# A change to a kernel

A Trainium2 kernel in raw Bass. Each change is traced through the code before it is run; then its result is given, and at the end why.

## The kernel

This version passes the check below. Parts that the changes do not touch are left out, as marked.

~~~python
from contextlib import ExitStack
import numpy as np
import concourse.bass as bass
from concourse import mybir
F32 = mybir.dt.float32
BF16 = mybir.dt.bfloat16
I32 = mybir.dt.int32
ALU = mybir.AluOpType
ACT = mybir.ActivationFunctionType
AX = mybir.AxisListType
P = 128
D = 256
HEADS, DH = 8, 32
NREL = 8
EPS = 1e-5
SLOPE = 0.2
CUTS = 0.04, 0.12, 0.27, 0.52
U = 16
REC = 8
PLACE = 7
# ... lines 21 to 26 stand in the diff
        self.n, self.size, self.rounds = n, size, n // size
    def at(self, i, u, back=0):
        q, s = divmod(u - back, self.size)
        j = i + q
        if isinstance(j, int) and not 0 <= self.size * j + s < self.n:
            return None
        return j, s
    def count(self, t, back=0):
        c = self.size * t[0] + t[1] + 1 - back
        return None if isinstance(c, int) and c <= 0 else c
    def run(self, eng, step, lag=0):
        for u in range(self.size):
            step(0, u)
        with eng.Fori(1, self.rounds - 1) as i:
            for u in range(self.size):
                step(i, u)
        for u in range(self.size):
            step(self.rounds - 1, u)
        for u in range(lag):
            step(self.rounds, u)
def peeled(eng, n, body):
    body(0)
    with eng.Fori(1, n) as i:
        body(i)
def wait_count(eng, sem, count):
    if count is not None and not (isinstance(count, int) and count <= 0):
        eng.wait_ge(sem, count)
class Places:
    def __init__(self, eng, values, ring, back, max_val):
        self.eng, self.values, self.ring, self.back, self.max_val = eng, values, ring, back, max_val
    def load(self, i):
        there = [(u, t) for u in range(self.ring.size) if (t := self.ring.at(i, u, self.back)) is not None]
        first, n = self.ring.count(there[0][1]) - 1, len(there)
        _, held = self.eng.bass.values_load_multi_w_load_instructions(
            self.values[0:1, bass.ds(first, n)], engines=[self.eng.engine], min_val=0, max_val=self.max_val,
            skip_runtime_bounds_check_because="the lists hold at most NB buckets' places, and offsets up to EP - P")
        self.held = {u: v for (u, _), v in zip(there, held)}
    def of(self, u):
        return self.held[u]
class Gate:
    def __init__(self, eng, semaphore):
        self.eng, self.semaphore = eng, semaphore
    def step(self):
        self.eng.sem_inc(self.semaphore, 1)
class Shapes:
    def __init__(self, n_nodes, n_edges):
        self.N, self.E = n_nodes, n_edges
        self.NB = -(-n_nodes // P)
        self.LAST = n_nodes - (self.NB - 1) * P
        cols = -(-n_edges // P)
        self.COLS = -(-cols // U) * U
        self.EP = P * self.COLS
        tiles = (n_edges + self.NB * (P - 1)) // P
        self.NT = -(-tiles // U) * U
        self.ND = -(-self.NB // 4) * 4
        assert n_edges > (P - 1) * self.COLS
        self.NOWHERE = float(P * (self.NB + 3))
def constants(nc, c, ctx):
    sh = c.sh
    sb = lambda name, shape, dt: ctx.enter_context(nc.sbuf_tensor(name, shape, dt))
    c.iota = sb("iota", [P, P], F32)
    c.iota_bf = sb("iota_bf", [P, P], BF16)
# ... lines 89 to 94 stand in the diff
    c.nbias = sb("nbias", [P, sh.NB], F32)
    with ExitStack() as st:
        sem = lambda name: nc.alloc_semaphore(name)
        made = sem("made")
        block = st.enter_context(nc.Block())
        @block.gpsimd
        def _(pool):
            nc.gpsimd.iota(c.iota[:, :], pattern=[[1, P]], base=0, channel_multiplier=0,
                           allow_small_or_imprecise_dtypes=True)
            nc.gpsimd.iota(c.iota_bf[:, :], pattern=[[1, P]], base=0, channel_multiplier=0,
                           allow_small_or_imprecise_dtypes=True)
# ... lines 106 to 115 stand in the diff
class Edges:
    def __init__(self, nc, c, kind, ctx):
        sh = c.sh
# ... lines 119 to 127 stand in the diff
    sh = c.sh
# ... lines 129 to 138 stand in the diff
        src_i, dst_i = sb("src_i", [P, COLS], I32), sb("dst_i", [P, COLS], I32)
        third = sb("third", [P, COLS * 3] if by_dst else [P, COLS], F32 if by_dst else I32)
# ... lines 141 to 194 stand in the diff
            nc.gpsimd.affine_select(out=before[:, :], in_=before[:, :], compare_op=ALU.is_gt, fill=0.0,
                                    base=0, pattern=[[1, P]], channel_multiplier=-1)
            nc.gpsimd.affine_select(out=upto[:, :], in_=upto[:, :], compare_op=ALU.is_ge, fill=0.0,
                                    base=0, pattern=[[1, P]], channel_multiplier=-1).then_inc(tri, 1)
            scatter.run(pool)
        @block.vector
        def _(dve):
            chained = [0]
            def link(instruction):
# ... lines 204 to 231 stand in the diff
                of3 = lambda ap: ap[:, :].rearrange("p (n k) -> p n k", k=3)
                link(nc.vector.tensor_copy(part(0), of3(third)))
                link(nc.vector.tensor_tensor(of3(rest), of3(third), part(0), ALU.subtract))
                link(nc.vector.tensor_copy(part(1), of3(rest)))
                link(nc.vector.tensor_tensor(of3(rest), of3(rest), part(1), ALU.subtract))
                nc.vector.tensor_copy(part(2), of3(rest)).then_inc(recorded, 1)
                nc.vector.tensor_tensor(mask[:, :], dst_i[:, :], next_i[:, :], ALU.is_gt).then_inc(compared, 1)
                dve.wait_ge(compared, 1)
                nc.vector.tensor_reduce(falls[:, :], mask[:, :], AX.X, ALU.add).then_inc(compared, 1)
            else:
# ... lines 242 to 254 stand in the diff
            link(nc.vector.tensor_copy(nt[0:NB, :], nt_i[0:NB, :]))
# ... lines 256 to 356 stand in the diff
        self.gate = Gate(nc.gpsimd, c.passed["pool"])
        if end > first:
            self.staged = nc.alloc_semaphore(f"staged_{edges.kind}_{first}")
            self.left = [nc.alloc_semaphore(f"left{h}_{edges.kind}_{first}") for h in range(2)]
    def run(self, pool):
        if self.end <= self.first:
            return
        nc, edges, half = self.nc, self.edges, U // 2
        def a_round(i):
            for h in range(2):
                column = U * (self.first + i) + half * h
                if not (isinstance(i, int) and i == 0):
                    pool.wait_ge(self.left[h], 16 * half * i)
                    self.gate.step()
                nc.gpsimd.tensor_copy(edges.stage_rec[:, h, :, :], edges.rec[:, bass.ds(column, half), :]).then_inc(self.staged, 1)
                pool.wait_ge(self.staged, 2 * i + h + 1)
                self.gate.step()
                for k in range(half):
                    nc.gpsimd.indirect_dma_start(
                        edges.to, bass.IndirectOffsetOnAxis(edges.stage_rec[:, h, k, PLACE:PLACE + 1].bitcast(I32), 0),
                        edges.stage_rec[:, h, k, :], None).then_inc(self.left[h], 16)
# ... lines 378 to 384 left out
def scatter_stage(nc, c, edges, first, end):
    with nc.Block() as block:
        scatter = Scatter(nc, c, edges, first, end)
        @block.gpsimd
        def _(pool):
            scatter.run(pool)
def edge_pass(nc, c, kind, table, width, index_word, mode):
    sh = c.sh
    NT = sh.NT
    base_f, place_i, off_i = c.tiles[kind]
    rec_d = c.rec_dst if kind == "dst" else c.rec_src
    ring = Ring(NT, U)
    lag = 9 if mode == "edge_mlp" else 8
    nm = f"{mode}_{index_word}_{kind}"
    cols = {"plain": D + 1, "edge_mlp": D, "attend": AW, "max": 0}[mode]
    with ExitStack() as st:
        sb = lambda name, shape, dt: st.enter_context(nc.sbuf_tensor(f"{name}_{nm}", shape, dt))
        pt = lambda name, shape=(P, 512): st.enter_context(nc.psum_tensor(f"{name}_{nm}", list(shape), F32))
        sem = lambda name: nc.alloc_semaphore(f"{name}_{nm}")
        rec = sb("recs", [P, U, REC], F32)
# ... lines 405 to 411 left out
        hots, sums, added, start = sem("hots"), sem("sums"), sem("added"), sem("start")
        cleared = sem("cleared")
        if mode == "edge_mlp":
# ... lines 415 to 423 left out
            spreads, w_split, w_laid, padded = sem("spreads"), sem("w_split"), sem("w_laid"), sem("padded")
# ... lines 425 to 457 left out
        block = st.enter_context(nc.Block())
        @block.sync
        def _(sp):
            if mode == "edge_mlp":
                sp.dma_start(w1b[:, :], c.w1t_in[D:D + 3, :]).then_inc(w_in, 16)
                sp.wait_ge(padded, 2)
# ... lines 464 to 470 left out
            offs = Places(nc.sync, off_i, ring, 0, sh.EP - P)
            def step(i, u):
# ... lines 473 to 483 left out
                sp.dma_start(rec[:, u, :], rec_d[bass.ds(off, P), :]).then_inc(rec_in[u], 16)
# ... lines 485 to 488 left out
        def _(pool):
            if mode == "edge_mlp":
                nc.gpsimd.memset(w27[:, :], 0.0).then_inc(padded, 1)
                nc.gpsimd.memset(spread[:, :, :, :], 0.0).then_inc(padded, 1)
# ... lines 493 to 508 left out
        def _(dve):
# ... lines 510 to 527 left out
            def add(i, u, back):
# ... lines 529 to 537 left out
                wait_count(dve, added, ring.count(t, 1))
                if mode == "max":
# ... lines 540 to 543 left out
                    here = c.top[:, :, :].rearrange("p b h -> p (b h)")[:, bass.ds(place, HEADS)]
                    nc.vector.tensor_tensor(here, here, top[:, k, :], ALU.max).then_inc(added, 1)
                else:
                    here = c.acc[:, :, :].rearrange("p b w -> p (b w)")[:, bass.ds(place, cols)]
                    nc.vector.tensor_tensor(here, here, psS[t[1] % banks][:, 0:cols], ALU.add).then_inc(added, 1)
            def begin(i, u):
# ... lines 550 to 554 left out
                nc.vector.tensor_tensor(rel[:, u // 4 % 2, :], rec[:, u:u + 4, 1],
                                        base_f[:, bass.ds(ring.count(t) - 1, 4)], ALU.subtract).then_inc(rels, 1)
            def one_hot(i, u):
# ... lines 558 to 561 left out
                iota = c.iota_bf if mode == "max" else c.iota
                nc.vector.tensor_tensor(hot[:, u:u + 4, :], iota[:, :].unsqueeze(1).to_broadcast([P, 4, P]),
                                        rel[:, u // 4 % 2, :].unsqueeze(2).to_broadcast([P, 4, P]), ALU.is_equal).then_inc(hots, 1)
            if mode == "plain":
                def step(i, u):
                    begin(i, u)
                    add(i, u, lag)
                    one_hot(i, u)
            elif mode == "edge_mlp":
                def step(i, u):
                    begin(i, u)
                    if (t := ring.at(i, u, 4)) is not None:
                        dve.wait_ge(row_in[t[1]], 16 * (t[0] + 1))
                        dve.wait_ge(edged, fours(t))
                        wait_count(dve, msgs, ring.count(t, 4))
                        nc.vector.tensor_tensor(pre[:, t[1] % 4, :], got[:, t[1], 0:D],
                                                psE[t[1] % 4][:, 0:D], ALU.add).then_inc(pres, 1)
                    add(i, u, lag)
                    one_hot(i, u)
            elif mode == "attend":
                def step(i, u):
# ... lines 583 to 586 left out
                    if scores is not None:
# ... lines 588 to 593 left out
                        nc.vector.tensor_tensor(z[:, k, :, :], n[:, :, 0:HEADS], got[:, scores[1] - 1:scores[1] + 1, D:AW],
                                                ALU.add).then_inc(zchain, 1)
                    if (t := ring.at(i, u, 10)) is not None:
                        dve.wait_ge(ws, pair(t) + 1)
                        nc.vector.tensor_tensor(
                            msg[:, t[1] % 8, 0:D].rearrange("p (h d) -> p h d", d=DH),
                            got[:, t[1], 0:D].rearrange("p (h d) -> p h d", d=DH),
                            msg[:, t[1] % 8, D:AW].unsqueeze(2).to_broadcast([P, HEADS, DH]), ALU.mult).then_inc(msgs, 1)
# ... lines 602 to 630 left out
        def _(act):
            if mode == "edge_mlp":
                act.wait_ge(padded, 2)
                def step(i, u):
                    if (t := ring.at(i, u)) is not None and u % 4 == 0:
# ... lines 636 to 638 left out
                        parts = rec[:, u:u + 4, :].bitcast(BF16)[:, :, 4:13]
# ... lines 640 to 653 left out
                def step(i, u):
                    if (t := ring.at(i, u, 7)) is not None and t[1] % 2:
                        act.wait_ge(zchain, 3 * pair(t) + 3)
                        wait_count(act, sums, ring.count(t, 8))
                        m = t[1] % 8
                        nc.scalar.activation(msg[:, m - 1:m + 1, D:AW], z[:, t[1] // 2 % 2, :, :], ACT.Exp).then_inc(ws, 1)
                    if (t := ring.at(i, u)) is not None:
                        act.wait_ge(turned, ring.count(t))
                        wait_count(act, nodes, ring.count(t, 4))
                        nc.scalar.copy(hotT[:, u % 4, :], psF[u % 2][:, 0:P]).then_inc(hotTs, 1)
                ring.run(act, step, lag=7)
            elif mode == "max":
                def step(i, u):
                    if (t := ring.at(i, u, 3)) is not None:
                        k = t[1] % 4
                        act.wait_ge(row_in[t[1]], 16 * (t[0] + 1))
                        wait_count(act, sums, ring.count(t, 4))
                        for h in range(HEADS // 2, HEADS):
                            last = nc.scalar.activation(diag[:, k, h, :], c.ident_bf[:, :], ACT.Copy, scale=got[:, t[1], h:h + 1])
                        last.then_inc(diag_a, 1)
                ring.run(act, step, lag=3)
        @block.tensor
        def _(pe):
# ... lines 677 to 687 left out
                def step(i, u):
                    gather_sum(i, u, 0, lambda t: got[:, t[1], 0:cols],
                               lambda t: [(row_in[t[1]], 16 * (t[0] + 1)), (hots, fours(t))])
# ... lines 691 to 729 left out
            else:
                def step(i, u):
                    if (t := ring.at(i, u, 4)) is not None:
                        k = t[1] % 4
                        ps = psM[k]
# ... lines 735 to 748 left out
        last = nc.vector.bn_stats(stats[:, u, :], c.x[:, bass.ds(G * i + u, 1), :].rearrange("p a d -> p (a d)"))
# ... lines 750 to 753 left out
        last = nc.vector.bn_aggr(moments[:, u, :], stats[:, u, :])
# ... lines 755 to 759 left out
def norm_ends(nc, c, dve, roots):
    begun, rooted, ended = roots
# ... lines 762 to 766 left out
def norm_roots(nc, c, act, roots):
    begun, rooted, ended = roots
# ... lines 769 to 772 left out
def stats_stage(nc, c, edges, first, end):
    sh = c.sh
    ring = Ring(sh.NB, 7)
    nm = "stats"
    with ExitStack() as st:
        sb = lambda name, shape, dt=F32: st.enter_context(nc.sbuf_tensor(f"{name}_{nm}", shape, dt))
        stats, moments = sb("stats", [P, 7, 6]), sb("moments", [P, 7, 2])
        stated = nc.alloc_semaphore(f"stated_{nm}")
        roots = [nc.alloc_semaphore(f"{x}_{nm}") for x in ("begun", "rooted", "ended")]
        scatter = Scatter(nc, c, edges, first, end)
        block = st.enter_context(nc.Block())
        @block.gpsimd
        def _(pool):
            scatter.run(pool)
        @block.vector
        def _(dve):
            gate = Gate(dve, c.passed["dve"])
            def a_round(i):
                norm_steps(nc, c, dve, gate, ring, i, (stats, moments), stated)
            peeled(dve, ring.rounds, a_round)
            norm_ends(nc, c, dve, roots)
        @block.scalar
        def _(act):
            norm_roots(nc, c, act, roots)
def table_stage(nc, c, layer, edges, first, end):
    sh = c.sh
    G = 7
    ring = Ring(sh.NB, G)
# ... lines 801 to 803 left out
    NBK = len(blocks)
    with ExitStack() as st:
        sb = lambda name, shape, dt=F32: st.enter_context(nc.sbuf_tensor(f"{name}_{nm}", shape, dt))
        pt = lambda name: st.enter_context(nc.psum_tensor(f"{name}_{nm}", [P, 512], F32))
        sem = lambda name: nc.alloc_semaphore(f"{name}_{nm}")
# ... lines 809 to 813 left out
        bias = sb("bias", [P, D])
        psT = [pt("psT0"), pt("psT1")]
        psO = [pt(f"psO{k}") for k in range(4)]
        w_in, hs, turned, hTs, made, outs = [sem(x) for x in ("w_in", "hs", "turned", "hTs", "made", "outs")]
        left = [sem(f"left{s}") for s in range(SL)]
        scatter = Scatter(nc, c, edges, first, end)
        block = st.enter_context(nc.Block())
        @block.gpsimd
        def _(pool):
            scatter.run(pool)
# ... lines 824 to 826 left out
        def _(sp):
# ... lines 828 to 834 left out
            def step(i, u):
                t = ring.at(i, u)
                T = ring.count(t) - 1
# ... lines 838 to 840 left out
                if layer == 1:
                    to = c.xtab.rearrange("(r n) d -> n r d", r=NREL)[bass.ds(P * T, rows), :, :]
# ... lines 843 to 857 left out
        def _(act):
            def step(i, u):
                if (t := ring.at(i, u)) is not None:
                    T = ring.count(t) - 1
                    wait_count(act, turned, ring.count(t, G))
                    nc.scalar.activation(h[:, u, :], c.x[:, bass.ds(T, 1), :].rearrange("p a d -> p (a d)"), ACT.Relu,
                                         bias=c.nbias[:, bass.ds(T, 1)], scale=c.rstd[:, bass.ds(T, 1)]).then_inc(hs, 1)
                if (t := ring.at(i, u, 2)) is not None:
                    act.wait_ge(turned, ring.count(t))
                    wait_count(act, made, ring.count(t, G - 2))
                    nc.scalar.copy(hT[:, t[1], :], psT[t[1] % 2][:, 0:D]).then_inc(hTs, 1)
            ring.run(act, step, lag=2)
        @block.vector
        def _(dve):
            def step(i, u):
# ... lines 873 to 876 left out
                for b, (a, z) in enumerate(blocks):
                    dve.wait_ge(made, NBK * (ring.count(t) - 1) + b + 1)
                    ps = psO[(NBK * u + b) % 4][:, 0:z - a]
# ... lines 880 to 887 left out
        def _(pe):
            pe.wait_ge(w_in, 16 * {0: 2, 1: NREL}[layer])
            def step(i, u):
# ... lines 891 to 896 left out
                if (t := ring.at(i, u, 1)) is not None:
                    pe.wait_ge(hTs, ring.count(t))
                    for b, (a, z) in enumerate(blocks):
                        n = NBK * (ring.count(t) - 1) + b
                        back = 4 if NBK * t[1] + b >= 4 else (4 if (NBK * G) % 4 == 0 else (NBK * t[1] + b) + 1)
# ... lines 902 to 908 left out
def sage_update(nc, c, edges, first, end):
    sh = c.sh
    G = 7
    ring = Ring(sh.NB, G)
    with ExitStack() as st:
        sb = lambda name, shape, dt=F32: st.enter_context(nc.sbuf_tensor(f"{name}_sage", shape, dt))
        pt = lambda name: st.enter_context(nc.psum_tensor(f"{name}_sage", [P, 512], F32))
        sem = lambda name: nc.alloc_semaphore(f"{name}_sage")
# ... lines 917 to 922 left out
        psT = [pt("psT0"), pt("psT1")]
        psO = [pt("psO0"), pt("psO1")]
        w_in, hns, turned, turned_back, made, rs, sqs, step_, stated = [sem(x) for x in (
            "w_in", "hns", "turned", "turned_back", "made", "rs", "sqs", "step_", "stated")]
        rooted = sem("rooted")
        roots = [sem(x) for x in ("begun", "rooted_all", "ended")]
        scatter = Scatter(nc, c, edges, first, end)
        block = st.enter_context(nc.Block())
        @block.gpsimd
        def _(pool):
            scatter.run(pool)
        @block.sync
        def _(sp):
            sp.dma_start(w[:, :, :], c.w2t_in.rearrange("(k p) n -> p k n", p=P)).then_inc(w_in, 16)
            sp.wait_ge(w_in, 16)
        @block.scalar
        def _(act):
            def step(i, u):
                if (t := ring.at(i, u)) is not None:
                    T = ring.count(t) - 1
# ... lines 943 to 1001 left out
def rgcn_update(nc, c):
    sh = c.sh
    G = 7
    ring = Ring(sh.NB, G)
    R = ring.rounds
    width = D + 2 * HEADS
    with ExitStack() as st:
        sb = lambda name, shape, dt=F32: st.enter_context(nc.sbuf_tensor(f"{name}_rgcn", shape, dt))
        pt = lambda name: st.enter_context(nc.psum_tensor(f"{name}_rgcn", [P, 512], F32))
        sem = lambda name: nc.alloc_semaphore(f"{name}_rgcn")
        flat = lambda ap: ap.rearrange("p a d -> p (a d)")
        bias = sb("bias", [P, D])
# ... lines 1014 to 1017 left out
        deg, pos = sb("deg", [P, sh.NB]), sb("pos", [P, sh.NB])
        stats, moments = sb("stats", [P, G, 6]), sb("moments", [P, G, 2])
        scl, shift = sb("scl", [P, G]), sb("shift", [P, G])
        psT = [pt("psT0"), pt("psT1")]
        psO = [pt(f"psO{k}") for k in range(4)]
        b_in, degs, deg_root, t1s, t2s, xs, stated = [sem(x) for x in ("b_in", "degs", "deg_root", "t1s", "t2s", "xs", "stated")]
        w_in, w_made, begun, rooted, scaled, normed = [sem(x) for x in ("w_in", "w_made", "begun", "rooted", "scaled", "normed")]
        hs, turned, hTs, made, outs, noted = [sem(x) for x in ("hs", "turned", "hTs", "made", "outs", "noted")]
        left = [sem(f"left{s}") for s in range(G)]
        block = st.enter_context(nc.Block())
# ... lines 1028 to 1046 left out
        def _(pool):
            pool.wait_ge(b_in, 16)
            def a_round(i):
                for s in range(G):
                    wait_count(pool, t2s, G * i)
                    nc.gpsimd.tensor_tensor(t1[:, s, :], flat(c.acc[:, bass.ds(G * i + s, 1), 0:D]), bias[:, :],
                                            ALU.add).then_inc(t1s, 1)
            peeled(pool, R, a_round)
# ... lines 1055 to 1174 left out
    sh = c.sh
    with ExitStack() as st:
        sb = lambda name, shape, dt=F32: st.enter_context(nc.sbuf_tensor(f"{name}_range", shape, dt))
        sem = lambda name: nc.alloc_semaphore(f"{name}_range")
# ... lines 1179 to 1181 left out
        tops, alls, chain = sem("tops"), sem("alls"), sem("chain")
        block = st.enter_context(nc.Block())
        by_head = c.node[:, 0:sh.NB, 0:HEADS].rearrange("p b h -> p h b")
        @block.gpsimd
        def _(pool):
            pool.wait_ge(tops, 3)
            nc.gpsimd.partition_all_reduce(every[:, :], most[:, :], P, bass.bass_isa.ReduceOp.max).then_inc(alls, 1)
# ... lines 1189 to 1203 left out
    sh = c.sh
    with ExitStack() as st:
        sb = lambda name, shape, dt=F32: st.enter_context(nc.sbuf_tensor(f"{name}_guard", shape, dt))
        m, z = sb("m", [P, sh.NB, HEADS]), sb("z", [P, sh.NB, HEADS])
        most, every, low = sb("most", [P, 1]), sb("every", [P, 1]), sb("low", [P, 1])
        chain, zs, mosts, alls = [nc.alloc_semaphore(f"{x}_guard") for x in ("chain", "zs", "mosts", "alls")]
        block = st.enter_context(nc.Block())
# ... lines 1211 to 1213 left out
        def _(pool):
            pool.wait_ge(mosts, 1)
            nc.gpsimd.partition_all_reduce(every[:, :], most[:, :], P, bass.bass_isa.ReduceOp.max).then_inc(alls, 1)
# ... lines 1217 to 1219 left out
            def link(instruction):
                n[0] += 1
                instruction.then_inc(chain, 1)
                dve.wait_ge(chain, n[0])
# ... lines 1224 to 1238 left out
        def _(act):
            act.wait_ge(zs, 1)
            nc.scalar.activation(c.own[:, :, :], z[:, :, :], ACT.Exp)
def attention_update(nc, c):
    sh = c.sh
    G = 7
    ring = Ring(sh.NB, G)
    N = sh.N
    with ExitStack() as st:
        sb = lambda name, shape, dt=F32: st.enter_context(nc.sbuf_tensor(f"{name}_gat", shape, dt))
        pt = lambda name: st.enter_context(nc.psum_tensor(f"{name}_gat", [P, 512], F32))
        sem = lambda name: nc.alloc_semaphore(f"{name}_gat")
# ... lines 1251 to 1253 left out
        bias, gamma, beta = sb("bias", [P, D]), sb("gamma", [P, D]), sb("beta", [P, D])
        mean, scale = sb("mean", [P, D]), sb("scale", [P, D])
# ... lines 1256 to 1258 left out
        par_in, rowed, chain, summed, centred, squared, varied, hs, xs, stated, freed = [sem(x) for x in (
            "par_in", "rowed", "chain", "summed", "centred", "squared", "varied", "hs", "xs", "stated", "freed")]
        zeroed, varied_rows = sem("zeroed"), sem("varied_rows")
        hb_s, xh_s, begun, rooted, shifted, outs = [sem(x) for x in ("hb_s", "xh_s", "begun", "rooted", "shifted", "outs")]
# ... lines 1263 to 1267 left out
        block = st.enter_context(nc.Block())
# ... lines 1269 to 1276 left out
            def step(i, u):
                t = ring.at(i, u)
                T = ring.count(t) - 1
                rows = sh.LAST if isinstance(T, int) and T == sh.NB - 1 else P
                wait_count(sp, freed, ring.count(t, G))
                sp.dma_start(own_row[0:rows, u, :], c.gtab[bass.ds(P * T, rows), :]).then_inc(own_in[u], 16)
# ... lines 1283 to 1413 left out
                def step(i, u):
                    t = ring.at(i, u)
                    T = ring.count(t) - 1
                    rows = sh.LAST if isinstance(T, int) and T == sh.NB - 1 else P
                    ready(t)
                    last = nc.tensor.matmul(ps[:, 0:D], c.ones[0:rows, :], rows_of(T, u, rows),
                                            start=isinstance(T, int) and T == 0, stop=isinstance(T, int) and T == sh.NB - 1,
                                            skip_group_check=True)
                    if each is not None:
                        last.then_inc(each, 1)
# ... lines 1424 to 1431 left out
    sh = c.sh
    G = 7
    ring = Ring(sh.NB, G)
    with ExitStack() as st:
        sb = lambda name, shape, dt=F32: st.enter_context(nc.sbuf_tensor(f"{name}_gcn", shape, dt))
        pt = lambda name: st.enter_context(nc.psum_tensor(f"{name}_gcn", [P, 512], F32))
        sem = lambda name: nc.alloc_semaphore(f"{name}_gcn")
        w, bias = sb("w", [P, 2, D]), sb("bias", [P, D])
        a, aT = sb("a", [P, G, D]), sb("aT", [P, G, D])
        y, z = sb("y", [P, G, D]), sb("z", [P, G, D])
        psT = [pt("psT0"), pt("psT1")]
        psO = [pt("psO0"), pt("psO1")]
        w_in, scaled, turned, aTs, made, ys, zs, outs = [sem(x) for x in (
            "w_in", "scaled", "turned", "aTs", "made", "ys", "zs", "outs")]
        left = [sem(f"left{s}") for s in range(G)]
        block = st.enter_context(nc.Block())
# ... lines 1448 to 1452 left out
            def step(i, u):
                t = ring.at(i, u)
                T = ring.count(t) - 1
                rows = sh.LAST if isinstance(T, int) and T == sh.NB - 1 else P
                sp.wait_ge(outs, ring.count(t))
                sp.dma_start(c.out[bass.ds(P * T, rows), :], z[0:rows, u, :]).then_inc(left[u], 16)
# ... lines 1459 to 1463 left out
        def _(act):
            def step(i, u):
                if (t := ring.at(i, u)) is not None:
                    T = ring.count(t) - 1
                    wait_count(act, turned, ring.count(t, G))
                    nc.scalar.activation(a[:, u, :], flat(c.acc[:, bass.ds(T, 1), 0:D]), ACT.Copy,
                                         scale=c.dinv[:, bass.ds(T, 1)]).then_inc(scaled, 1)
                if (t := ring.at(i, u, 2)) is not None:
                    act.wait_ge(turned, ring.count(t))
                    wait_count(act, made, ring.count(t, G - 2))
                    nc.scalar.copy(aT[:, t[1], :], psT[t[1] % 2][:, 0:D]).then_inc(aTs, 1)
            ring.run(act, step, lag=2)
# ... lines 1476 to 1513 left out
        self.sh = sh
# ... lines 1515 to 1519 left out
    sh = Shapes(x_in.shape[0], src_in.shape[0])
    c = Core(sh)
    c.x_in, c.src_in, c.dst_in, c.attr_in, c.type_in = x_in, src_in, dst_in, attr_in, type_in
# ... lines 1523 to 1531 left out
        sb = lambda name, shape, dt=F32: ctx.enter_context(nc.sbuf_tensor(name, shape, dt))
        c.tiles = {k: (sb(f"base_{k}", [P, sh.NT]), sb(f"place_{k}", [1, sh.NT], I32), sb(f"off_{k}", [1, sh.NT], I32))
                   for k in ("dst", "src")}
        c.node_i = sb("node_i", [1, sh.NT], I32)
        c.unsorted, c.wide = sb("unsorted", [1, 1], I32), sb("wide", [1, 1], I32)
        c.passed = {e: ctx.enter_context(nc.semaphore(f"passed_{e}")) for e in ("sp", "dve", "pool")}
# ... lines 1538 to 1560 left out
        c.own = sb("own", [P, sh.NB, HEADS])
# ... lines 1562 to 1591 left out
~~~

## The check

Each version is built for the chip and then run in the instruction-level simulator with its race detector on. The run must end, and the outputs must be finite and agree with the reference within bounds. A version can fail by a data race, a semaphore race, a deadlock, NaN or inf, wrong values, a read of memory that it has not written, or a refusal by the build. The simulator fills memory that was never written with NaN and refuses most reads of bytes that still belong to an earlier tile.

## Change 1, to the kernel above

~~~diff
--- before.py
+++ after.py
@@ -21,6 +21,7 @@
 AW = D + HEADS
 BIG = 1e30
 SPAN = 60.0
+AWAY = 131072.0
 class Ring:
     def __init__(self, n, size):
         assert n % size == 0 and n // size >= 3
@@ -89,6 +90,9 @@
     c.ident = sb("ident", [P, P], F32)
     c.ident_bf = sb("ident_bf", [P, P], BF16)
     c.ones = sb("ones", [P, P], F32)
+    c.row_of = sb("row_of", [P, 2 * sh.NB], BF16)
+    c.digit_of = sb("digit_of", [P, sh.NB], BF16)
+    c.rank_of = sb("rank_of", [P, P], BF16)
     c.x = sb("x_sb", [P, sh.NB, D], F32)
     c.stat = sb("stat", [P, sh.NB, 2], F32)
     c.rstd = sb("rstd", [P, sh.NB], F32)
@@ -106,10 +110,23 @@
             nc.gpsimd.memset(c.ones[:, :], 1.0).then_inc(made, 1)
             nc.gpsimd.memset(c.ident[:, :], 0.0).then_inc(made, 1)
             nc.gpsimd.memset(c.ident_bf[:, :], 0.0).then_inc(made, 1)
-            pool.wait_ge(made, 3)
+            nc.gpsimd.memset(c.row_of[:, :], 0.0).then_inc(made, 1)
+            nc.gpsimd.memset(c.digit_of[:, :], 0.0).then_inc(made, 1)
+            nc.gpsimd.memset(c.rank_of[:, :], 1.0).then_inc(made, 1)
+            pool.wait_ge(made, 6)
             for m in (c.ident, c.ident_bf):
                 nc.gpsimd.affine_select(out=m[:, :], in_=m[:, :], compare_op=ALU.not_equal, fill=1.0,
                                         base=0, pattern=[[-1, P]], channel_multiplier=1)
+            nc.gpsimd.memset(c.row_of[:, sh.NB - 1:sh.NB], 1.0)
+            nc.gpsimd.affine_select(out=c.digit_of[:, :], in_=c.digit_of[:, :], compare_op=ALU.not_equal, fill=1.0,
+                                    base=0, pattern=[[-1, sh.NB]], channel_multiplier=1).then_inc(made, 1)
+            nc.gpsimd.affine_select(out=c.rank_of[:, :], in_=c.rank_of[:, :], compare_op=ALU.is_ge, fill=0.0,
+                                    base=0, pattern=[[1, P]], channel_multiplier=-1).then_inc(made, 1)
+            pool.wait_ge(made, 8)
+            nc.gpsimd.affine_select(out=c.digit_of[:, :], in_=c.digit_of[:, :], compare_op=ALU.not_equal, fill=1.0,
+                                    base=-64, pattern=[[-1, sh.NB]], channel_multiplier=1)
+            nc.gpsimd.affine_select(out=c.rank_of[:, :], in_=c.rank_of[:, :], compare_op=ALU.not_equal, fill=AWAY,
+                                    base=0, pattern=[[1, P]], channel_multiplier=-1)
         @block.vector
         def _(dve):
             nc.vector.memset(c.x[:, sh.NB - 1, :], 0.0)
@@ -119,9 +136,8 @@
         sb = lambda name, shape, dt=F32: ctx.enter_context(nc.sbuf_tensor(f"{name}_{kind}", shape, dt))
         self.kind = kind
         self.rec = sb("rec", [P, sh.COLS, REC])
-        self.key = sb("key", [P, sh.COLS])
-        self.offs = sb("offs", [P, sh.ND])
-        self.digits = sb("digits", [P, sh.ND])
+        self.key = sb("key", [P, sh.COLS], BF16)
+        self.begins = sb("begins", [P, sh.COLS], BF16)
         self.stage_rec = sb("stage_rec", [P, 2, U // 2, REC])
         self.to = c.rec_dst if kind == "dst" else c.rec_src
 def list_stage(nc, c, edges, other=None, first=0, end=0):
@@ -129,10 +145,9 @@
     NB, ND, COLS, NT = sh.NB, sh.ND, sh.COLS, sh.NT
     kind = edges.kind
     by_dst = kind == "dst"
-    rec, key, offs, digits = edges.rec, edges.key, edges.offs, edges.digits
+    rec, key, begins = edges.rec, edges.key, edges.begins
     base_f, place_i, off_i = c.tiles[kind]
     own = sh.E - (P - 1) * COLS
-    counts_ring = Ring(ND, 4)
     with ExitStack() as st:
         sb = lambda name, shape, dt=F32: st.enter_context(nc.sbuf_tensor(f"{name}_{kind}", shape, dt))
         sem = lambda name: nc.alloc_semaphore(f"{name}_{kind}")
@@ -141,54 +156,62 @@
         next_i = sb("next_i", [P, COLS], I32) if by_dst else None
         rest = sb("rest", [P, COLS * 3]) if by_dst else None
         key_i, mask = sb("key_i", [P, COLS], I32), sb("mask", [P, COLS])
-        key_bf, same = sb("key_bf", [P, COLS], BF16), sb("same", [P, 4, COLS], BF16)
-        allone = sb("allone", [P, ND])
+        same = sb("same", [P, 4, COLS], BF16)
+        allone, incl, whole = sb("allone", [P, COLS]), sb("incl", [P, COLS]), sb("whole", [P, COLS])
         falls = sb("falls", [P, 1])
-        counts, tot, incl = sb("counts", [P, ND]), sb("tot", [P, ND]), sb("incl", [P, ND])
         before = sb("before", [P, P])
         upto = sb("upto", [P, P])
         nb, nt_i, nt, over = sb("nb", [P, 1]), sb("nt_i", [P, 1], I32), sb("nt", [P, 1]), sb("over", [P, 1])
+        starts = sb("starts", [P, 1])
         past, tile_no = sb("past", [P, NT]), sb("tile_no", [P, NT])
         off_f = sb("off_f", [P, NT])
-        ps = [st.enter_context(nc.psum_tensor(f"ps{k}_{kind}", [P, 512], F32)) for k in range(8)]
-        loaded, zeroed, tri = sem("loaded"), sem("zeroed"), sem("tri")
-        counted, totals, tiled = sem("counted"), sem("totals"), sem("tiled")
+        psT = st.enter_context(nc.psum_tensor(f"psT_{kind}", [P, 1024], F32))
+        ps = [st.enter_context(nc.psum_tensor(f"ps{k}_{kind}", [P, 512], F32)) for k in range(6)]
+        key_in, rest_in, zeroed, tri = sem("key_in"), sem("rest_in"), sem("zeroed"), sem("tri")
+        masked, counted, ranked, tiled = sem("masked"), sem("counted"), sem("ranked"), sem("tiled")
         prefixed, listed, summed, compared, fallen = [sem(x) for x in ("prefixed", "listed", "summed", "compared", "fallen")]
-        chain, recorded, written, x_in = sem("chain"), sem("recorded"), sem("written"), sem("x_in")
+        chain, recorded, written, x_in, begun = sem("chain"), sem("recorded"), sem("written"), sem("x_in"), sem("begun")
         scatter = Scatter(nc, c, other, first, end)
         block = st.enter_context(nc.Block())
         halves = ((0, 512), (512, NT)) if NT > 512 else ((0, NT),)
-        loads = 3 * 2 + (2 if by_dst else 0)
+        col_halves = ((0, 512), (512, COLS)) if COLS > 512 else ((0, COLS),)
+        MANY = (P - 1) // 16 * 16
+        def load(eng, to, of, w, ahead, landed):
+            for p, q in ((0, MANY), (MANY, P - 1)):
+                eng.dma_start(to[p:q, :], of[p * COLS * w + ahead:q * COLS * w + ahead].rearrange("(p n) -> p n", p=q - p)
+                              ).then_inc(landed, 16)
+            full = (P - 1) * COLS * w
+            eng.dma_start(to[P - 1:P, 0:own * w - ahead], of[full + ahead:full + own * w].rearrange("(p n) -> p n", p=1)
+                          ).then_inc(landed, 16)
         @block.sync
         def _(sp):
             sp.wait_ge(zeroed, 2)
-            parts = [(src_i, c.src_in, 1, 0), (dst_i, c.dst_in, 1, 0),
-                     (third, c.attr_in if by_dst else c.type_in, 3 if by_dst else 1, 0)]
+            load(sp, *((dst_i, c.dst_in) if by_dst else (src_i, c.src_in)), 1, 0, key_in)
             if by_dst:
-                parts.append((next_i, c.dst_in, 1, 1))
-            for to, of, w, ahead in parts:
-                full = (P - 1) * COLS * w
-                sp.dma_start(to[0:P - 1, :], of[ahead:full + ahead].rearrange("(p n) -> p n", p=P - 1)).then_inc(loaded, 16)
-                sp.dma_start(to[P - 1:P, 0:own * w - ahead], of[full + ahead:full + own * w].rearrange("(p n) -> p n", p=1)
-                             ).then_inc(loaded, 16)
-            if not by_dst:
+                load(sp, next_i, c.dst_in, 1, 1, rest_in)
+            else:
                 full = (sh.NB - 1) * P
                 sp.dma_start(c.x[:, 0:sh.NB - 1, :],
                              c.x_in[0:full, :].rearrange("(i p) d -> p i d", p=P)).then_inc(x_in, 16)
                 sp.dma_start(c.x[0:sh.LAST, sh.NB - 1, :], c.x_in[full:sh.N, :]).then_inc(x_in, 16)
                 sp.wait_ge(x_in, 32)
-            sp.wait_ge(loaded, 16 * loads)
+            sp.wait_ge(key_in, 48)
             if by_dst:
                 sp.wait_ge(recorded, 1)
                 sp.dma_start(edges.to.rearrange("(p n) w -> p (n w)", p=P), rec[:, :, :].rearrange("p n w -> p (n w)")).then_inc(written, 16)
                 sp.wait_ge(written, 16)
+        @block.scalar
+        def _(act):
+            act.wait_ge(zeroed, 2)
+            load(act, *((src_i, c.src_in) if by_dst else (dst_i, c.dst_in)), 1, 0, rest_in)
+            load(act, third, c.attr_in if by_dst else c.type_in, 3 if by_dst else 1, 0, rest_in)
+            act.wait_ge(rest_in, 48 * (3 if by_dst else 2))
         @block.gpsimd
         def _(pool):
             nc.gpsimd.memset(third[:, :], 0.0 if by_dst else 0).then_inc(zeroed, 1)
-            nc.gpsimd.iota(digits[:, :], pattern=[[1, ND]], base=0, channel_multiplier=0,
-                           allow_small_or_imprecise_dtypes=True)
             nc.gpsimd.iota(tile_no[:, :], pattern=[[1, NT]], base=0, channel_multiplier=0,
                            allow_small_or_imprecise_dtypes=True)
+            nc.gpsimd.memset(begins[:, :], 0.0).then_inc(begun, 1)
             nc.gpsimd.memset(before[:, :], 1.0)
             nc.gpsimd.memset(upto[:, :], 1.0).then_inc(tri, 1)
             pool.wait_ge(tri, 1)
@@ -204,28 +227,22 @@
                 chained[0] += 1
                 instruction.then_inc(chain, 1)
                 dve.wait_ge(chain, chained[0])
-            nc.vector.memset(allone[:, :], 1.0)
             nc.vector.memset(src_i[:, :], 0 if by_dst else int(sh.NOWHERE))
             if by_dst:
                 nc.vector.memset(next_i[:, :], int(sh.NOWHERE))
             nc.vector.memset(dst_i[:, :], int(sh.NOWHERE) if by_dst else 0).then_inc(zeroed, 1)
+            nc.vector.memset(allone[:, :], 1.0)
             link(nc.vector.memset(rec[:, :, :], 0.0))
-            dve.wait_ge(loaded, 16 * loads)
+            dve.wait_ge(key_in, 48)
             node_i = dst_i if by_dst else src_i
             rec_i = rec[:, :, :].bitcast(I32)
             link(nc.vector.tensor_single_scalar(key_i[:, :], node_i[:, :], 7, ALU.arith_shift_right))
+            link(nc.vector.tensor_copy(key[:, :], key_i[:, :]))
+            for d in range(NB):
+                wait_count(dve, counted, d - 3)
+                nc.vector.tensor_scalar(same[:, d % 4, :], key[:, :], float(d), None, ALU.is_equal).then_inc(masked, 1)
             nc.vector.tensor_copy(rec[:, :, 1], node_i[:, :])
-            nc.vector.tensor_copy(key_bf[:, :], key_i[:, :])
-            link(nc.vector.tensor_copy(key[:, :], key_i[:, :]))
-            dve.wait_ge(tri, 2)
-            def count(i, u):
-                t = counts_ring.at(i, u)
-                wait_count(dve, counted, counts_ring.count(t, 4))
-                d = counts_ring.count(t) - 1
-                nc.vector.tensor_scalar(same[:, u, :], key_bf[:, :], digits[:, bass.ds(d, 1)], None, ALU.is_equal,
-                                        ALU.add, accum_out=counts[:, bass.ds(d, 1)]).then_inc(counted, 1)
-            counts_ring.run(dve, count)
-            dve.wait_ge(counted, ND)
+            dve.wait_ge(rest_in, 48 * (3 if by_dst else 2))
             if by_dst:
                 nc.vector.tensor_copy(rec_i[:, :, 0], src_i[:, :])
                 part = lambda k: rec[:, :, :].bitcast(BF16)[:, :, 4 + 3 * k:7 + 3 * k]
@@ -242,13 +259,10 @@
                 nc.vector.tensor_copy(rec_i[:, :, 2], dst_i[:, :])
                 link(nc.vector.tensor_scalar(rec_i[:, :, 0], third[:, :], sh.N, None, ALU.mult))
                 link(nc.vector.tensor_tensor(rec_i[:, :, 0], rec_i[:, :, 0], dst_i[:, :], ALU.add))
-            dve.wait_ge(totals, 2)
-            link(nc.vector.tensor_copy(tot[:, :], ps[1][:, 0:ND]))
-            link(nc.vector.tensor_tensor_scan(incl[:, :], allone[:, :], tot[:, :], 0.0, ALU.mult, ALU.add))
-            link(nc.vector.tensor_tensor(incl[:, :], incl[:, :], tot[:, :], ALU.subtract))
-            link(nc.vector.scalar_tensor_tensor(offs[:, :], incl[:, :], -1.0, ps[0][:, 0:ND], ALU.add, ALU.add))
-            dve.wait_ge(totals, 3)
-            link(nc.vector.tensor_copy(nb[0:NB, :], ps[2][0:NB, 0:1]))
+            dve.wait_ge(counted, NB)
+            link(nc.vector.tensor_tensor_scan(incl[0:NB, :], allone[0:NB, :], psT[0:NB, 0:COLS], 0.0, ALU.mult, ALU.add))
+            nc.vector.tensor_copy(nb[0:NB, :], incl[0:NB, COLS - 1:COLS]).then_inc(ranked, 1)
+            dve.wait_ge(ranked, 1)
             link(nc.vector.tensor_scalar(nt[0:NB, :], nb[0:NB, :], float(P - 1), None, ALU.add))
             link(nc.vector.tensor_copy(nt_i[0:NB, :], nt[0:NB, :]))
             link(nc.vector.tensor_single_scalar(nt_i[0:NB, :], nt_i[0:NB, :], 7, ALU.arith_shift_right))
@@ -256,101 +270,102 @@
             nc.vector.scalar_tensor_tensor(over[0:NB, :], nt[0:NB, :], float(-P), nb[0:NB, :],
                                            ALU.mult, ALU.add).then_inc(tiled, 1)
             dve.wait_ge(prefixed, 1)
-            link(nc.vector.tensor_copy(nb[0:NB, :], ps[2][0:NB, 8:9]))
-            nc.vector.tensor_scalar(past[0:NB, :], tile_no[0:NB, :], nb[0:NB, 0:1], None,
+            link(nc.vector.tensor_copy(starts[0:NB, :], ps[5][0:NB, 8:9]))
+            link(nc.vector.scalar_tensor_tensor(whole[0:NB, :], incl[0:NB, :], starts[0:NB, 0:1], psT[0:NB, 0:COLS],
+                                                ALU.add, ALU.subtract))
+            dve.wait_ge(prefixed, 2)
+            link(nc.vector.tensor_copy(nt[0:NB, :], ps[0][0:NB, 0:1]))
+            nc.vector.tensor_scalar(past[0:NB, :], tile_no[0:NB, :], nt[0:NB, 0:1], None,
                                     ALU.is_ge).then_inc(listed, 1)
+            dve.wait_ge(begun, 1)
+            link(nc.vector.tensor_copy(begins[0:NB, :], whole[0:NB, :]))
+            link(nc.vector.tensor_tensor(begins[64:64 + NB, :], whole[0:NB, :], begins[0:NB, :], ALU.subtract))
             dve.wait_ge(summed, 2 * len(halves))
             for k, (a, z) in enumerate(halves):
-                nc.vector.tensor_scalar(base_f[:, a:z], ps[3 + k][:, 0:z - a], float(P), None, ALU.mult)
-                nc.vector.tensor_scalar(place_i[:, a:z], ps[3 + k][0:1, 0:z - a], float(AW), None, ALU.mult)
+                nc.vector.tensor_scalar(base_f[:, a:z], ps[1 + k][:, 0:z - a], float(P), None, ALU.mult)
+                nc.vector.tensor_scalar(place_i[:, a:z], ps[1 + k][0:1, 0:z - a], float(AW), None, ALU.mult)
                 if by_dst:
-                    nc.vector.tensor_scalar(c.node_i[:, a:z], ps[3 + k][0:1, 0:z - a], float(2 * HEADS), None, ALU.mult)
-                link(nc.vector.scalar_tensor_tensor(off_f[:, a:z], tile_no[:, a:z], float(P), ps[5 + k][:, 0:z - a],
+                    nc.vector.tensor_scalar(c.node_i[:, a:z], ps[1 + k][0:1, 0:z - a], float(2 * HEADS), None, ALU.mult)
+                link(nc.vector.scalar_tensor_tensor(off_f[:, a:z], tile_no[:, a:z], float(P), ps[3 + k][:, 0:z - a],
                                                     ALU.mult, ALU.add))
             link(nc.vector.tensor_scalar(off_i[:, :], off_f[0:1, :], float(sh.EP - P), None, ALU.min))
             if by_dst:
                 dve.wait_ge(fallen, 1)
-                link(nc.vector.tensor_copy(c.unsorted[:, :], ps[7][0:1, 0:1]))
+                link(nc.vector.tensor_copy(c.unsorted[:, :], ps[5][0:1, 0:1]))
         @block.tensor
         def _(pe):
+            for d in range(NB):
+                pe.wait_ge(masked, d + 1)
+                for a, z in col_halves:
+                    last = nc.tensor.matmul(psT[0:NB, a:z], c.row_of[:, NB - 1 - d:2 * NB - 1 - d], same[:, d % 4, a:z],
+                                            start=(d == 0), stop=(d == NB - 1), skip_group_check=True)
+                last.then_inc(counted, 1)
             pe.wait_ge(tri, 2)
-            pe.wait_ge(counted, ND)
-            nc.tensor.matmul(ps[0][:, 0:ND], before[:, :], counts[:, :], start=True, stop=True).then_inc(totals, 1)
-            nc.tensor.matmul(ps[1][:, 0:ND], c.ones[:, :], counts[:, :], start=True, stop=True).then_inc(totals, 1)
-            nc.tensor.matmul(ps[2][0:ND, 0:1], counts[:, :], c.ones[:, 0:1], start=True, stop=True).then_inc(totals, 1)
             if by_dst:
                 pe.wait_ge(compared, 2)
-                nc.tensor.matmul(ps[7][:, 0:1], c.ones[:, :], falls[:, :], start=True, stop=True).then_inc(fallen, 1)
+                nc.tensor.matmul(ps[5][:, 0:1], c.ones[:, :], falls[:, :], start=True, stop=True).then_inc(fallen, 1)
+            pe.wait_ge(ranked, 1)
+            nc.tensor.matmul(ps[5][0:NB, 8:9], before[0:NB, 0:NB], nb[0:NB, 0:1], start=True, stop=True).then_inc(prefixed, 1)
             pe.wait_ge(tiled, 1)
-            nc.tensor.matmul(ps[2][0:NB, 8:9], upto[0:NB, 0:NB], nt[0:NB, 0:1], start=True, stop=True).then_inc(prefixed, 1)
+            nc.tensor.matmul(ps[0][0:NB, 0:1], upto[0:NB, 0:NB], nt[0:NB, 0:1], start=True, stop=True).then_inc(prefixed, 1)
             pe.wait_ge(listed, 1)
             for k, (a, z) in enumerate(halves):
-                nc.tensor.matmul(ps[3 + k][:, 0:z - a], c.ones[0:NB, :], past[0:NB, a:z], start=True, stop=True).then_inc(summed, 1)
-                nc.tensor.matmul(ps[5 + k][:, 0:z - a], over[0:NB, 0:1].to_broadcast([NB, P]), past[0:NB, a:z],
+                nc.tensor.matmul(ps[1 + k][:, 0:z - a], c.ones[0:NB, :], past[0:NB, a:z], start=True, stop=True).then_inc(summed, 1)
+                nc.tensor.matmul(ps[3 + k][:, 0:z - a], over[0:NB, 0:1].to_broadcast([NB, P]), past[0:NB, a:z],
                                  start=True, stop=True).then_inc(summed, 1)
 def place_stage(nc, c, edges):
     sh = c.sh
-    ND, COLS = sh.ND, sh.COLS
+    NB, COLS = sh.NB, sh.COLS
     kind = edges.kind
-    ring = Ring(ND, 4)
     with ExitStack() as st:
         sb = lambda name, shape, dt=F32: st.enter_context(nc.sbuf_tensor(f"{name}_{kind}", shape, dt))
         sem = lambda name: nc.alloc_semaphore(f"{name}_{kind}")
-        pos, allone = sb("pos", [P, COLS]), sb("alls", [P, COLS])
-        minus = sb("minus", [P, ND])
-        gap, mask, run = sb("gap", [P, 4, COLS]), sb("masks", [P, 4, COLS]), sb("run", [P, 4, COLS])
-        ready, gaps, masks, runs, found, added = [sem(x) for x in ("ready", "gaps", "masks", "runs", "found", "added")]
+        pos, same = sb("pos", [P, COLS]), sb("own", [P, 4, COLS], BF16)
+        psG = [st.enter_context(nc.psum_tensor(f"psG{k}_{kind}", [P, 1024], F32)) for k in range(4)]
+        masked, ranked, raised, padded = sem("masked_here"), sem("ranked_here"), sem("raised"), sem("padded_here")
         block = st.enter_context(nc.Block())
+        col_halves = ((0, 512), (512, COLS)) if COLS > 512 else ((0, COLS),)
         @block.gpsimd
         def _(pool):
-            nc.gpsimd.iota(pos[:, :], pattern=[[1, COLS]], base=0, channel_multiplier=COLS,
-                           allow_small_or_imprecise_dtypes=True).then_inc(added, 1)
-            pool.wait_ge(added, 1)
+            nc.gpsimd.iota(pos[:, :], pattern=[[1, COLS]], base=int(AWAY), channel_multiplier=COLS,
+                           allow_small_or_imprecise_dtypes=True).then_inc(padded, 1)
+            pool.wait_ge(padded, 1)
             nc.gpsimd.affine_select(out=pos[:, :], in_=pos[:, :], compare_op=ALU.is_ge, fill=0.0,
-                                    base=-sh.E, pattern=[[1, COLS]], channel_multiplier=COLS).then_inc(added, 1)
-            def step(i, u):
-                t = ring.at(i, u)
-                pool.wait_ge(found, ring.count(t))
-                pool.wait_ge(added, ring.count(t) + 1)
-                nc.gpsimd.tensor_tensor(pos[:, :], pos[:, :], run[:, u, :], ALU.add).then_inc(added, 1)
-            ring.run(pool, step)
+                                    base=-sh.E, pattern=[[1, COLS]], channel_multiplier=COLS).then_inc(padded, 1)
+        @block.vector
+        def _(dve):
+            for d in range(NB + 2):
+                if d < NB:
+                    wait_count(dve, ranked, d - 3)
+                    nc.vector.tensor_scalar(same[:, d % 4, :], edges.key[:, :], float(d), None, ALU.is_equal).then_inc(masked, 1)
+                if d == 2:
+                    dve.wait_ge(padded, 2)
+                if d >= 2:
+                    dve.wait_ge(ranked, d - 1)
+                    wait_count(dve, raised, d - 2)
+                    nc.vector.tensor_tensor(pos[:, :], pos[:, :], psG[(d - 2) % 4][:, 0:COLS], ALU.max).then_inc(raised, 1)
+            dve.wait_ge(raised, NB)
+            nc.vector.tensor_scalar(edges.rec[:, :, PLACE:PLACE + 1].bitcast(I32).rearrange("p n a -> p (n a)"), pos[:, :],
+                                    -AWAY, None, ALU.add)
+        @block.tensor
+        def _(pe):
+            for d in range(NB):
+                wait_count(pe, raised, d - 3)
+                ps = psG[d % 4]
+                for a, z in col_halves:
+                    nc.tensor.matmul(ps[:, a:z], c.digit_of[0:64 + NB, d:d + 1].to_broadcast([64 + NB, P]),
+                                     edges.begins[0:64 + NB, a:z], start=True, stop=False, skip_group_check=True)
+                pe.wait_ge(masked, d + 1)
+                for a, z in col_halves:
+                    last = nc.tensor.matmul(ps[:, a:z], c.rank_of[:, :], same[:, d % 4, a:z],
+                                            start=False, stop=True, skip_group_check=True)
+                last.then_inc(ranked, 1)
         @block.scalar
         def _(act):
-            act.wait_ge(ready, 1)
-            def step(i, u):
-                t = ring.at(i, u)
-                wait_count(act, masks, ring.count(t, 4))
-                nc.scalar.activation(gap[:, u, :], edges.key[:, :], ACT.Abs, bias=minus[:, bass.ds(ring.count(t) - 1, 1)]).then_inc(gaps, 1)
-                act.wait_ge(gaps, ring.count(t))
-                wait_count(act, found, ring.count(t, 4))
-                nc.scalar.activation(mask[:, u, :], gap[:, u, :], ACT.Relu, bias=c.ones[:, 0:1], scale=-1.0).then_inc(masks, 1)
-            ring.run(act, step)
-        @block.vector
-        def _(dve):
-            nc.vector.memset(allone[:, :], 1.0)
-            nc.vector.tensor_scalar(minus[:, :], edges.digits[:, :], -1.0, None, ALU.mult).then_inc(ready, 1)
-            dve.wait_ge(ready, 1)
-            def step(i, u):
-                if (t := ring.at(i, u)) is not None:
-                    dve.wait_ge(masks, ring.count(t))
-                    back = ring.count(t, 4)
-                    if back is not None:
-                        dve.wait_ge(added, back + 2)
-                    nc.vector.tensor_tensor_scan(run[:, u, :], allone[:, :], mask[:, u, :], 0.0, ALU.mult, ALU.add).then_inc(runs, 1)
-                if (t := ring.at(i, u, 1)) is not None:
-                    dve.wait_ge(runs, ring.count(t))
-                    here = run[:, t[1], :]
-                    nc.vector.scalar_tensor_tensor(here, here, edges.offs[:, bass.ds(ring.count(t) - 1, 1)],
-                                                   mask[:, t[1], :], ALU.add, ALU.mult).then_inc(found, 1)
-            ring.run(dve, step, lag=1)
-            dve.wait_ge(added, ND + 2)
-            nc.vector.tensor_copy(edges.rec[:, :, PLACE:PLACE + 1].bitcast(I32).rearrange("p n a -> p (n a)"), pos[:, :])
-        @block.tensor
-        def _(pe):
-            pe.wait_ge(added, ND + 2)
+            act.wait_ge(raised, NB)
         @block.sync
         def _(sp):
-            sp.wait_ge(added, ND + 2)
+            sp.wait_ge(raised, NB)
 class Scatter:
     def __init__(self, nc, c, edges, first, end):
         self.nc, self.edges, self.first, self.end = nc, edges, first, end
~~~

### Trace

1. Diff in order.
- Header: adds `AWAY` = 131072.
- Constants: adds bf16 `row_of`, `digit_of` and `rank_of`; `made` now runs to 6, then 8.
- `Edges`: `key` becomes bf16, `begins` (bf16) arrives, `offs` and `digits` go.
- `list_stage` loads: split in three and spread over SP and ACT, with `key_in` and `rest_in`.
- `list_stage` counts: moved from accumulator outputs to PE sums in `psT` (2 banks) beside six single banks.
- `list_stage` prefixes: a scan gives `incl`, then `starts`, `whole` and `begins`.
- `place_stage`: rewritten with four 2-bank `psG` and `masked`, `ranked`, `raised`, `padded`.

2. Constants. Three old and three new memsets bring `made` to 6, and `pool.wait_ge(made, 6)` covers every in-place edit, including the column memset of `row_of`. The first `digit_of` and `rank_of` selects give 7 and 8, then `pool.wait_ge(made, 8)` precedes the second pair. This matters because the second pair edits in place what the first pair wrote. Values: `digit_of[j, j]` = 1 and `digit_of[64+j, j]` = 1. `rank_of[p, m]` is 1 for m > p, 0 for m < p, and 2^17 on the diagonal, which is exact in bf16.

3. Loads. `MANY` = 127 // 16 * 16 = 112, so rows 0-111, 112-126 and 127 are covered once each. With `ahead` = 1 the middle slice ends at 127*COLS + 1, inside E because `n_edges > (P - 1) * COLS`. Each load adds 48. For dst, `rest_in` receives next, src and third: 144 = 48*3. For src it receives dst and type: 96 = 48*2. Could a partial value satisfy a wait? Every wait asks for the full total, so no. Both issuing queues first wait `zeroed` 2, from Pool's `third` and from DVE's last index memset.

4. Removed DVE wait on `tri`. It also ordered Pool's `tile_no` iota before its DVE reader. Is that edge lost? The first read of `tile_no` follows `dve.wait_ge(prefixed, 2)`. PE reached those matmuls only after `pe.wait_ge(tri, 2)`, signalled by a Pool instruction later than the iota. Each Q7 core works through its own share in order, and that completion covers all eight, so the edge survives through PE.

5. Count loop. `key` is linked before d = 0. At d = 0..3 DVE waits for nothing. At d = 4 it waits `counted` 1, which means matmul 0 has read slot 0; at d = 20 it waits 17, the matmul of d = 16; at d = NB-1 it waits NB-4. PE waits `masked` d + 1, and one increment on the last half is enough since the Trainium skill's TensorE page has matmuls complete in program order. The slice `NB-1-d : 2*NB-1-d` puts the 1 at relative column d, so row d of `psT` receives the column sums and other rows add zero. `start` occurs at d = 0 once per half, each half in its own bank. Those 2 banks plus 6 fill 8.

6. Prefix chain. The scan reads `psT[0:NB, 0:COLS]` after `counted` NB; it is the sole PSUM input, and nothing writes those banks any more. `nb` is the last column and `ranked` 1 is waited by both DVE and PE. PE writes `ps[5][0:NB, 8:9]` with the strict `before`, giving bucket starts. `whole` = incl + starts - column count, an exclusive position. `nt` is overwritten only after `prefixed` 2, so the `upto` matmul has finished reading it; `nb` is no longer overwritten.

7. Does the second `start=True` in bank 5 spoil the fallen count in column 0? The PSUM page says the flag clears bits, not data, and the fallen group is one finished matmul. DVE reads column 0 after `fallen` and after all PE work on that bank, so neither a lost value nor a collision follows. PE's order, `compared` 2 then `ranked` 1, matches DVE's production order, so there is no cycle.

8. `begins`. Pool memsets it and signals `begun`; DVE waits before writing rows 0..NB-1, links, then writes rows 64..64+NB-1. Its two SBUF inputs both start at partition 0. Rows NB..63 keep zero. Precision: a position below 2^17 rounds to bf16 with residual at most 256, and integers up to 256 are exact in bf16. This assumes round-to-nearest conversion, about which the Trainium skill does not say. NB above 64 would leave the partitions, and COLS above 1024 would leave `psT`; the shape values are not printed. The existing two NT halves of at most 512 columns make COLS fit.

9. Place arithmetic. For bucket d, `psG` = hi + lo + (lower partitions with key d) + 2^17 where the element itself has key d. An edge's own bucket yields 2^17 + place; any other bucket yields at most E, below 2^17 for COLS within 1024. Padding keeps AWAY + index, since its key NB + 3 matches nothing and every `psG` there is below its start value. `max` therefore selects the right value and subtracting `AWAY` is exact in fp32. Places form a permutation, column-major inside a bucket; the sorted dst route still uses raw order with the same bucket starts.

10. Place synchronisation. At d = 2 DVE waits `padded` 2 and `ranked` 1, then raises bucket 0. At d = 3 it waits `ranked` 2 and `raised` 1, so the `pos` chain is ordered. At d = 20 mask slot 0 needs `ranked` 17, then `psG[2]` needs `ranked` 19 and `raised` 18. At d = NB + 1 it waits `ranked` NB and `raised` NB - 1. PE at d = 4 waits `raised` 1 before reusing `psG[0]`; at d = NB - 1 it waits NB - 4. DVE has always raised far enough for PE to proceed, so no cycle exists. The four tensors hold eight distinct banks; both matmul groups per half open with `start=True` and finish without another start in that bank.

11. Resources. The Edges buffers exchange an fp32 key for two bf16 arrays of equal bytes and drop two. List scratch grows by `incl` and `whole` and a wider `allone`, about 12*COLS bytes less 2*COLS for `key_bf` and the small ND arrays. Peak space and the semaphore total cannot be formed from the printed lines; semaphores grow by three per list and shrink by two per place.

12. Weighing. No ordering or arithmetic fault appears. The riskiest new access is DVE's read of `psG[(d - 2) % 4]` against PE's reuse, closed by `dve.wait_ge(ranked, d - 1)` and `wait_count(pe, raised, d - 3)`. What remains is unseen shape, space or semaphore limits, which would show as a build refusal. The forecast is a pass.

Verdict before the run: it passes the check (chance of passing: 82 in 100).

### Result

The version passed the check. It also gave the right result on a Trainium2 chip.

## Why change 1 passed

A near version failed with a data race:

~~~text
PsumBankConflict: PSUM bank conflict (core 0): PE WRITE(ps0_src) and the earlier DVE READ(ps0_src) both use PSUM bank 2, partitions 0-31, and nothing orders them: the earlier instruction is DVE instruction #68 and engine PE is only synchronized with DVE instructions through #67.
Prior Instruction I-254 : DVE TensorCopy wait:S[prefixed_src]>=1 out=[dt.float32@starts_src_set:[[1, 49], [1, 1]]] in=[dt.float32@ps0_src_set:[[512, 49], [1, 1]]]  update:S[chain_src]++1
[cut]
~~~

From that version to this one:

~~~diff
--- before.py
+++ after.py
@@ -271,9 +271,9 @@
                                            ALU.mult, ALU.add).then_inc(tiled, 1)
             dve.wait_ge(prefixed, 1)
-            link(nc.vector.tensor_copy(starts[0:NB, :], ps[0][0:NB, 0:1]))
+            link(nc.vector.tensor_copy(starts[0:NB, :], ps[5][0:NB, 8:9]))
             link(nc.vector.scalar_tensor_tensor(whole[0:NB, :], incl[0:NB, :], starts[0:NB, 0:1], psT[0:NB, 0:COLS],
                                                 ALU.add, ALU.subtract))
             dve.wait_ge(prefixed, 2)
-            link(nc.vector.tensor_copy(nt[0:NB, :], ps[0][0:NB, 8:9]))
+            link(nc.vector.tensor_copy(nt[0:NB, :], ps[0][0:NB, 0:1]))
             nc.vector.tensor_scalar(past[0:NB, :], tile_no[0:NB, :], nt[0:NB, 0:1], None,
                                     ALU.is_ge).then_inc(listed, 1)
@@ -306,7 +306,7 @@
                 nc.tensor.matmul(ps[5][:, 0:1], c.ones[:, :], falls[:, :], start=True, stop=True).then_inc(fallen, 1)
             pe.wait_ge(ranked, 1)
-            nc.tensor.matmul(ps[0][0:NB, 0:1], before[0:NB, 0:NB], nb[0:NB, 0:1], start=True, stop=True).then_inc(prefixed, 1)
+            nc.tensor.matmul(ps[5][0:NB, 8:9], before[0:NB, 0:NB], nb[0:NB, 0:1], start=True, stop=True).then_inc(prefixed, 1)
             pe.wait_ge(tiled, 1)
-            nc.tensor.matmul(ps[0][0:NB, 8:9], upto[0:NB, 0:NB], nt[0:NB, 0:1], start=True, stop=True).then_inc(prefixed, 1)
+            nc.tensor.matmul(ps[0][0:NB, 0:1], upto[0:NB, 0:NB], nt[0:NB, 0:1], start=True, stop=True).then_inc(prefixed, 1)
             pe.wait_ge(listed, 1)
             for k, (a, z) in enumerate(halves):
@@ -361,4 +361,7 @@
                                             start=False, stop=True, skip_group_check=True)
                 last.then_inc(ranked, 1)
+        @block.scalar
+        def _(act):
+            act.wait_ge(raised, NB)
         @block.sync
         def _(sp):
~~~

The delicate place is the handoff of two prefix sums from PE to DVE in `list_stage`. PE writes the first sum and raises `prefixed` to 1. It then waits only `tiled` before writing the second sum. DVE raises `tiled` before it waits for `prefixed` 1 and copies into `starts`, so nothing orders that copy before PE's second write.

In the near version both sums lay in `ps[0]`, at columns 0 and 8. The message names DVE I-254, the `starts` copy with wait `prefixed_src` >= 1, and a PE write to the same bank, partitions 0-31. PE is synchronized only through DVE #67, while the copy is #68. The PE instruction is not printed, but in the near version only the `before` and `upto` matmuls write `ps[0]`, and the copy waits for the `before` matmul, so it is the `upto` matmul. Different columns do not help: the PSUM page says to guard by bank and quadrant, not by address.

Here the first sum goes to `ps[5][0:NB, 8:9]` and the second to `ps[0][0:NB, 0:1]`. The copy and the later write therefore use different banks. The diff also adds a scalar-engine wait on `raised` in `place_stage`, which orders neither of these two instructions. DVE reads `ps[0]` only after `dve.wait_ge(prefixed, 2)`. The other PE write to `ps[5]`, for `falls`, is issued before the first sum. The kernel before the change shared `ps[2]` safely, because DVE copied column 0 before it raised `tiled`.

The trace in hindsight. The forecast was right. Steps 6 and 7 carry most of the decision: they follow `prefixed` and the use of bank 5. They do not pair the `starts` copy with the `upto` matmul that may run beside it, which is the pair the separate banks protect. Step 12 names the `psG` reuse as riskiest, and its waits do hold. 

The build and run settle the open limits for the tested shape: space, semaphores, `NB` and `COLS` fit, and the message shows 49 partitions. The outputs agree, so the bf16 split that step 8 assumed is accurate enough for this input. The remark in step 9 on the sorted dst route rests partly on left-out lines.

To carry over. When a change moves a DVE read of PSUM past the semaphore increment that releases PE's next matmul, check whether that matmul writes the same bank and quadrant, even at other columns.
